# A change to a kernel

A Trainium2 kernel in raw Bass. Each change is traced through the code before it is run; then its result is given, and at the end why.

## The inputs

From the reference program:

~~~python
kernel_name = 'mk_adj_preln_d2_adj_r2_287347'
_drawn_inputs = setup_inputs
def setup_inputs(seed: int=0):
    np.random.seed(seed)
    _w = jnp.asarray
    def _rec_inputs():
        import jax
        import jax.numpy as jnp
        _gk = jax.random.key(seed)
        x = -0.0005207 + 1.001 * jax.random.normal(jax.random.fold_in(_gk, 1), (4096, 128), jnp.float32)
        _w = (1.0 + jnp.arange(4096, dtype=jnp.float32)) ** (-0.5)
        _w = _w / _w.mean()
        _pij = jnp.clip(0.000488281 * _w[:, None] * _w[None, :], 0.0, 1.0)
        _a = jax.random.uniform(jax.random.fold_in(_gk, 2), (4096, 4096)) < _pij
        _af = _a.astype(jnp.float32)
        adj = _af
        return (x, adj)
    x, adj = _rec_inputs()
    def _L0_gnn_setup():
        import jax, jax.numpy as jnp
        import numpy as np
        NEG_INF = -9000000000000000.0
        NEG_SLOPE = 0.2
        key = jax.random.key(seed)
        k1, k2, k3, k4 = jax.random.split(key, 4)
        N, d_in, d_out = (4096, 128, 128)
        x = jax.random.normal(k1, (N, d_in), dtype=jnp.float32)
        adj = jax.random.randint(k2, (N, N), 0, 2).astype(jnp.float32)
        W = jax.random.normal(k3, (d_in, d_out), dtype=jnp.float32) * (1.0 / np.sqrt(d_in))
        a = jax.random.normal(k4, (2 * d_out,), dtype=jnp.float32) * (1.0 / np.sqrt(2 * d_out))
        return {'x': x, 'adj': adj, 'W': W, 'a': a}
    _L0_gnn_all = _L0_gnn_setup()
    _L0_gnn_in = {k: v for k, v in _L0_gnn_all.items() if k in ('W', 'a')}
    del _L0_gnn_all
    def _L1_gnn_setup():
        import jax, jax.numpy as jnp
        import numpy as np
        N = 4096
        D = 128
        CUTOFF = 1.0
        MU = 1.0
        SIGMA = 0.5
        def sensitivity(r, mu, sigma):
            return jnp.exp(-(1.0 / r - 1.0 / mu) ** 2 / (2.0 * sigma * sigma))
        key = jax.random.key(seed)
        k_z, k_d, k_w = jax.random.split(key, 3)
        z = jax.random.normal(k_z, (N, D), dtype=jnp.float32)
        dist_matrix = jax.random.uniform(k_d, (N, N), dtype=jnp.float32) * 2.0 + 0.05
        W = jax.random.normal(k_w, (D, D), dtype=jnp.float32)
        B = jnp.zeros((D,), dtype=jnp.float32)
        return {'z': z, 'dist_matrix': dist_matrix, 'W': W, 'B': B}
    _L1_gnn_all = _L1_gnn_setup()
    _L1_gnn_in = {k: v for k, v in _L1_gnn_all.items() if k in ('W', 'B')}
    del _L1_gnn_all
    return {'x': x, 'adj': adj, 'L0_gnn_W': _L0_gnn_in['W'], 'L0_gnn_a': _L0_gnn_in['a'], 'L1_gnn_W': _L1_gnn_in['W'], 'L1_gnn_B': _L1_gnn_in['B']}
def setup_inputs(seed=0):
    import zlib
    import numpy as np
    out = dict(_drawn_inputs(seed))
    spreads = {'L1_gnn_B': (0.0, 0.1)}
    factors = {}
    for name, (base, spread) in spreads.items():
        noise = np.random.default_rng([zlib.crc32(name.encode()), seed]).standard_normal(out[name].shape)
        drawn = base * np.exp(spread * noise) if base else spread * noise
        out[name] = jnp.asarray(drawn.astype(out[name].dtype))
    for name, factor in factors.items():
        out[name] = (out[name] * factor).astype(out[name].dtype)
    return out
~~~

## The kernel

This version passes the check below. Parts that the changes do not touch are left out, as marked.

~~~python
import concourse.bass as bass
from concourse import mybir
from contextlib import ExitStack
REDUCE_MAX = bass.bass_isa.ReduceOp.max
N, D, P = 4096, 128, 128
NB = N // P
SG = 4
HR = N // SG
KB = HR // P
CC = 4
CW = N // CC
HK = 4
CHUNKS = SG * CC * 2
AR = 6
BW = 512
E1 = D + 1
QA, AA, ONE, WH, SS, DD, TW = 0, 1, 2, 3, 131, 132, 133
GW, AQ, GQ = E1 + 1, 0, 1
# ... lines 19 to 34 left out
GE = 8
# ... lines 36 to 38 left out
LAST_PARTS = [(0, 3), (3, 6), (6, KB)]
STORES = SG - 1 + len(LAST_PARTS)
JUDGED = 6
def segments(n):
    bounds = {P} | {BW * b for b in range(1, N // BW + 1)}
    low, high = P ** 0.5, N ** 0.5
    for i in range(1, n):
        at = int((low + (high - low) * i / n) ** 2) // 8 * 8
        if all(abs(at - b) >= 16 for b in bounds):
            bounds.add(at)
    bounds = sorted(bounds)
    return [(lo // BW, lo % BW, lo % BW + hi - lo) for lo, hi in zip(bounds, bounds[1:])]
# ... lines 51 to 64 left out
ROUNDS = [slots // GE for _, slots, _, _, _ in PIECES]
LANE_SLOTS = [own for _, _, own, _, _ in PIECES]
LANE_GROUPS = [own // GE for own in LANE_SLOTS]
REST = [slots - own for _, slots, own, _, _ in PIECES]
SHARED_SLOTS = [shared for _, _, _, shared, _ in PIECES]
SHARED_ROUNDS = [(LEFT if n == HANDED else shared) // 8 for n, shared in enumerate(SHARED_SLOTS)]
SET_LANES = [lanes for _, _, _, _, lanes in PIECES]
SHARES = [n for n, shared in enumerate(SHARED_SLOTS) if shared]
TURNS = [SHARED_SLOTS[n] // SET_LANES[n] if n in SHARES else 0 for n in range(len(PIECES))]
FIRST_GROUP = [sum(LANE_GROUPS[:n]) + sum(m < n for m in SHARES) for n in range(len(PIECES))]
GROUPS = sum(LANE_GROUPS) + len(SHARES)
PIECE_OF_GROUP = [n for n, own in enumerate(LANE_GROUPS) for _ in range(own + (n in SHARES))]
SUPER_OF_GROUP = [SUPER_OF_PIECE[n] for n in PIECE_OF_GROUP]
IS_SHARED = [g == FIRST_GROUP[n] + LANE_GROUPS[n] for g, n in enumerate(PIECE_OF_GROUP)]
ROWS_OF_GROUP = [TURNS[n] if IS_SHARED[g] else GE for g, n in enumerate(PIECE_OF_GROUP)]
LAST_TURNS = ROWS_OF_GROUP[-1]
MAX_LANE = max(LANE_SLOTS)
# ... lines 82 to 120 left out
def gnn_program(nc, x, adj, w0, a0, w1, b1, out):
# ... lines 122 to 132 left out
    with ctx:
# ... lines 134 to 138 left out
        x_sb = sb("x_sb", [P, NB, D])
        pool_mem = sb("gathered_rows", [P, RING_GROUPS * GE * GW])
# ... lines 141 to 151 left out
        spread = sb("spread", [P, 2, GE * KB, LANES])
        summed = sb("summed", [P, KB, E1])
# ... lines 154 to 162 left out
        same_lane = sb("same_lane", [P, LANES, GE])
# ... lines 164 to 167 left out
        turn_of_p = sb("turn_of_p", [P, KB])
# ... lines 169 to 187 left out
        placed = sb("placed", [P, MAX_LANE // GE, P])
# ... lines 189 to 217 left out
        edge_w = sb("edge_w", [P, GE, KB])
        full = sb("full", [P, len(PIECES), 3])
        bad_v = sb("bad_v", [P, NVC])
        rden = sb("rden", [P, KB])
# ... lines 222 to 231 left out
        hub_rows = hub_w[:, 0, :, :].rearrange("p b i -> p (b i)")[:, 0:E1]
# ... lines 233 to 259 left out
        oct_words = placed[0:LANES, 1, :]
# ... lines 261 to 266 left out
        bank = [ctx.enter_context(nc.psum_tensor(f"bank{n}", [P, 512], fp32)) for n in range(8)]
# ... lines 268 to 273 left out
        def acc_of(s, t):
            return acc_bank(s, t // 3)[:, t % 3 * E1:(t % 3 + 1) * E1]
# ... lines 276 to 298 left out
        picked, removed, full_seen, placed_set, words_done, decode_step, index_set, bits_set, table_stored = (
            sem(n) for n in ("picked", "removed", "full_seen", "placed_set", "words_done", "decode_step", "index_set", "bits_set",
# ... lines 301 to 304 left out
        weight_step, spread_set, scattered, acc_read, epilogue_step, stored = (
            sem(n) for n in ("weight_step", "spread_set", "scattered", "acc_read", "epilogue_step",
# ... lines 307 to 309 left out
        shared_set, s_by_quad_set, oct_set, s_by_oct_set, quads_done, r_quad_set, merged, shared_cand_set, shared_picked, shared_removed = (
            sem(n) for n in ("shared_set", "s_by_quad_set", "oct_set", "s_by_oct_set", "quads_done", "r_quad_set", "merged", "shared_cand_set",
                             "shared_picked", "shared_removed"))
# ... lines 313 to 327 left out
        def _(sp):
# ... lines 329 to 332 left out
            def store(s):
                sp.wait_ge(acc_read, s + 1)
                sp.dma_start(out_supers[s], x_sb[:, s * KB:(s + 1) * KB, :]).then_inc(stored, 16)
            for o in range(XO):
                sp.dma_start(x_sb[:, o * BPO:(o + 1) * BPO, :], x_octants[o // 2, o % 2]).then_inc(x_loaded[o], 16)
# ... lines 338 to 353 left out
            for n, (lo, hi) in enumerate(LAST_PARTS):
                sp.wait_ge(part_finished, n + 1)
                sp.dma_start(out_supers[SG - 1][:, lo:hi, :],
                             x_sb[:, (SG - 1) * KB + lo:(SG - 1) * KB + hi, :]).then_inc(stored, 16)
            sp.wait_ge(flag_set, 1)
            general = sp.value_load(flag[0:1, 0:1])
            with sp.If(general != 0):
                sp.wait_ge(stored, 16 * STORES)
                for o in range(XO):
                    sp.dma_start(x_sb[:, o * BPO:(o + 1) * BPO, :], x_octants[o // 2, o % 2]).then_inc(g_x, 16)
# ... lines 364 to 392 left out
        def _(pool):
# ... lines 394 to 397 left out
            nc.gpsimd.tensor_scalar(offdiag[:, :], ident[:, :], -1.0, 1.0, ALU.mult, ALU.add).then_inc(code_set, 1)
# ... lines 399 to 430 left out
            def scale_rows(s):
                blocks = slice(s * KB, (s + 1) * KB)
                nc.gpsimd.tensor_tensor(scaled[:, blocks, GQ:GQ + E1], whe[:, blocks, ONE:ONE + E1],
                                        whe[:, blocks, QA:QA + 1].broadcast_to([P, KB, E1]),
# ... lines 435 to 449 left out
            for g in range(GROUPS):
# ... lines 451 to 457 left out
                for t in range(ROWS_OF_GROUP[g]):
                    at = (g - FIRST_GROUP[n]) * GE + t
                    row_of = shared_index[:, SHARES.index(n) % 2, t:t + 1] if IS_SHARED[g] else index[:, n % 3, at:at + 1]
                    pool.indirect_dma_start(
                        out=rows[:, g % RING_GROUPS * GE + t, :], out_offset=None, in_=table,
# ... lines 463 to 478 left out
            nc.gpsimd.tensor_tensor(excess[:, :], excess[:, :], signs[:, :], ALU.add).then_inc(judged, 1)
# ... lines 480 to 483 left out
        def _(pe):
# ... lines 485 to 498 left out
            def project(n):
                pe.wait_ge(hT_copied, n + 1)
                for half in range(2):
                    if n >= 1:
                        pe.wait_ge(whe_copied, 2 * n - 1 + half)
                    for b in range(2):
                        nb = 4 * n + 2 * half + b
                        last = nc.tensor.matmul(bank[6 + half][:, b * (D + 2):(b + 1) * (D + 2)], hT[:, nb * P:(nb + 1) * P],
                                                w0_sb[:, :], start=(b == 0), stop=(b == 1), skip_group_check=True)
                    last.then_inc(whe_done, 1)
            def turn_hub(i):
# ... lines 510 to 514 left out
                for half in range(2):
                    for b in range(4):
                        last = nc.tensor.matmul(bank[4 + half][:, b * P:(b + 1) * P], columns[:, 4 * half + b, :],
                                                ident_bf[:, :], start=True, stop=True, skip_group_check=True)
                    last.then_inc(hub_turned, 1)
            def turn_columns(i):
                s, c, h = chunk(i)
                to = bank[6] if s == 0 else bank[7]
# ... lines 523 to 532 left out
                for k in range(HK):
                    if s + h + k:
                        last = nc.tensor.matmul(to[:, k * P:(k + 1) * P], ring_hi[:, i % AR, k * CW:k * CW + P],
                                                ident_bf[:, :], start=True, stop=True, skip_group_check=True)
                last.then_inc(col_turned, 1)
            def pack(i):
# ... lines 539 to 548 left out
                for half in range(2):
                    to = word_bank(step, half)
                    if h == 0:
                        if step >= 2:
                            pe.wait_ge(scanned, 2 * (step - 2) + half + 1)
                        nc.tensor.matmul(to[:, :], code_w[:, 2 * c + half, :], codes[:, :], start=True, stop=False,
                                         skip_group_check=True)
                    for k in ks:
                        row_at = k % HK * CW + half * BW
                        own = k * P - half * BW
                        if i in CLEANED and 0 <= own < BW:
                            parts = [(0, own), (own + P, BW)]
                            nc.tensor.matmul(to[:, own:own + P], pack_w[:, k, :], clean[:, i % 2, k % HK, :],
                                             start=False, stop=(k == KB - 1), skip_group_check=True)
                        else:
                            parts = [(0, BW)]
                        for lo, hi in parts:
                            if hi > lo:
                                last = nc.tensor.matmul(to[:, lo:hi], pack_w[:, k, :],
                                                        ring_hi[:, i % AR, row_at + lo:row_at + hi], start=False,
                                                        stop=(k == KB - 1), skip_group_check=True)
# ... lines 570 to 575 left out
            def row_scores(s, half):
                if s == 0:
                    to = bank[4 + half]
                elif s == 1:
                    pe.wait_ge(col_w_set, 2)
                    to = bank[5 + half]
                else:
                    if half:
                        pe.wait_ge(r_rows_set, 2 * s + 1)
                    elif s == 2:
                        pe.wait_ge(shared_on_set, 2)
                    else:
                        pe.wait_ge(col_w_set, 6)
                    to = bank[7]
                for b in range(4):
                    nb = KB * s + 4 * half + b
                    last = nc.tensor.transpose(to[:, b * P:(b + 1) * P], whe[:, nb, SS:SS + 1].broadcast_to([P, P]),
                                               ident[:, :])
                last.then_inc(r_rows_done, 1)
            def hub_group(m):
                pe.wait_ge(hub_w_set, m + 1)
                if m == 0:
                    pe.wait_ge(r_quad_set, 5)
                for b in range(4):
                    last = nc.tensor.matmul(bank[7][:, 0:E1], hub_w[:, m % 2, b, :],
                                            whe[:, 4 * HUB_ORDER[m] + b, ONE:ONE + E1],
                                            start=(m + b == 0), stop=(m + b == XO + 2))
                last.then_inc(hub_added, 1)
            def place(n):
                to = bank[4] if n == 0 else bank[7]
                if n == 0:
                    pe.wait_ge(hub_kept, 2 * CC)
                elif n == 2:
                    pe.wait_ge(r_rows_set, 2 * SG)
                elif n == 4:
                    pe.wait_ge(shared_cand_set, n)
                else:
                    pe.wait_ge(col_w_set, 2 * SUPER_OF_PIECE[n] + 2)
# ... lines 614 to 619 stand in the diff
                    last = nc.tensor.matmul(to[0:sets, at:at + REST[n]], own[:, q, :],
# ... lines 621 to 632 stand in the diff
                    pe.wait_ge(bits_set, n + 1)
                pe.wait_ge(shared_placed_set, SHARES.index(n) + 1)
                if SET_LANES[n] == OL:
                    words, turns = shared_placed[0:LANES, :], turn_of_tq[0:LANES, 0:TURNS[n]]
                else:
                    words, turns = shared_placed[:, :], (turn_of_tq if TURNS[n] == KB else half_of_tq)[:, :]
                nc.tensor.matmul(to[:, SHARED_COL:SHARED_COL + TURNS[n]], words, turns, start=True, stop=True, skip_group_check=True).then_inc(shared_done, 1)
            def quad_scores(pair):
                if pair:
                    pe.wait_ge(r_quad_set, 1)
                pe.wait_ge(s_by_quad_set, 1)
                pe.wait_ge(shared_set, 7)
                if pair:
                    nc.tensor.matmul(bank[7][:, 0:KB * 32], same_pair, s_by_quad[:, KB * 32:2 * KB * 32], start=True,
                                     stop=True).then_inc(quads_done, 1)
                else:
                    nc.tensor.matmul(bank[7][:, :], same_quad,
                                     s_by_quad.rearrange("p (h o n) -> p o h n", h=2, o=2)[:, 0, :, :], start=True,
                                     stop=True).then_inc(quads_done, 1)
            def oct_scores():
                pe.wait_ge(r_quad_set, 3)
                pe.wait_ge(s_by_oct_set, 1)
                pe.wait_ge(oct_set, 4)
                nc.tensor.matmul(bank[7][:, :], same_oct, s_by_oct, start=True, stop=True).then_inc(quads_done, 1)
            def add_columns(s):
                pe.wait_ge(col_w_set, 2 * s + 2)
                pe.wait_ge(hub_square_clear, 1)
                pe.wait_ge(hub_whe_loaded, 16)
                if s == 0:
                    pe.wait_ge(r_rows_set, 4)
                    pe.wait_ge(r_slots_set, 1)
                    pe.wait_ge(shared_on_set, 1)
                elif s < SG - 1:
                    pe.wait_ge(acc_read, s)
                weights = col_weights(s)
                for t in range(KB):
                    if s == SG - 1 and t in (0, 6):
                        pe.wait_ge(scanned, 2 * (STEPS - 1) + t // 6)
                    last = nc.tensor.matmul(acc_of(s, t), weights[:, t, :], hub_whe[:, GQ:GQ + E1], start=(t % 3 == 0),
                                            stop=True, skip_group_check=True)
                last.then_inc(col_added, 1)
            def add_own(s):
                pe.wait_ge(own_w_set, s + 1)
                for t in range(KB):
                    last = nc.tensor.matmul(acc_of(s, t), own_w[:, t, :], whe[:, s * KB + t, ONE:ONE + E1], start=False,
                                            stop=True, skip_group_check=True)
                last.then_inc(own_added, 1)
            def scatter_turn(g, t):
                whole = ROWS_OF_GROUP[g] == GE
                turn = t if whole else t // 2
                at = t if whole else half_at(t)
                return nc.tensor.matmul(acc_of(SUPER_OF_GROUP[g], t), spread[:, g % 2, at * KB:(at + 1) * KB, :],
                                        rows[:, g % RING_GROUPS * GE + turn, GQ:GQ + E1], start=False, stop=True,
                                        skip_group_check=True)
            def scatter(g):
                pe.wait_ge(gathered[g % RING_GROUPS], gathered_upto(g))
                pe.wait_ge(spread_set, g + 1)
                for t in range(KB):
                    last = scatter_turn(g, t)
                last.then_inc(scattered, 1)
# ... lines 693 to 703 left out
            def spread_hub():
                pe.wait_ge(hub_rows_set, 1)
                where = ident[:, :].rearrange("p (m t) -> p t m", t=KB)
                for t in range(KB):
                    last = nc.tensor.matmul(acc_of(0, t)[0:P // KB, :], where[:, t, :], hub_rows, start=False,
                                            stop=True, skip_group_check=True)
# ... lines 710 to 718 left out
            row_scores(0, 0)
            row_scores(0, 1)
            lane_scores()
            for i in range(CHUNKS):
                pack(i)
                if chunk(i)[0] == 0 and i % 2 == 0:
                    if i == 0:
                        pe.wait_ge(r_rows_set, 2)
                    turn_hub(i)
                if chunk(i)[1] == 0:
                    turn_columns(i)
                if i == QUAD_SCORES_AT:
                    quad_scores(0)
                if i == PAIR_SCORES_AT:
                    quad_scores(1)
                if i == OCT_SCORES_AT:
                    oct_scores()
                if i in PLACE_AT:
                    place(PLACE_AT[i])
                for m in HUB_AT.get(i - 1, ()):
                    hub_group(m)
                if i == SPREAD_HUB_AT:
                    spread_hub()
                if i in ADD_COLUMNS_AT:
                    add_columns(ADD_COLUMNS_AT[i])
                if i in ADD_OWN_AT:
                    add_own(ADD_OWN_AT[i])
                for s, half in ROW_SCORES_AT.get(i, ()):
                    row_scores(s, half)
                if i in PLACE_SHARED_AT:
                    place_shared(PLACE_SHARED_AT[i])
                if i in SCATTER_AT:
# ... lines 751 to 760 stand in the diff
            scatter_last(1)
            scatter_last(2)
            scatter_last(3)
            count_bad()
            def general_transposes(tr, ev, t):
                for n in range(8):
                    if n >= 4:
                        pe.wait_ge(ev, t * 8 + n - 3)
                    for b in range(4):
                        jb = 4 * n + b
                        last = nc.tensor.transpose(bank[n % 4][:, b * P:(b + 1) * P],
                                                   g_weight[:, jb * P:(jb + 1) * P], ident[:, :])
                    last.then_inc(tr, 1)
            pe.wait_ge(flag_set, 1)
            general = pe.value_load(flag[0:1, 0:1])
            with pe.If(general != 0):
                pe.wait_ge(g_ones, 1)
                for n in range(8):
                    pe.wait_ge(g_diag, n + 1)
                    if n >= 2:
                        pe.wait_ge(g_drow_set, n - 1)
                    nc.tensor.matmul(bank[n % 2][:, :], ones, g_diag_d, start=True, stop=True).then_inc(g_drow, 1)
                pe.wait_ge(g_drow_set, 8)
                pe.wait_ge(g_w1, 16)
                with pe.Fori(0, NB) as t:
                    pe.wait_ge(g0_exp, t + 1)
                    general_transposes(g0_tr, g0_ev, t)
                    pe.wait_ge(g0_ev, t * 8 + 8)
                    for jb in range(NB):
                        last = nc.tensor.matmul(bank[4][:, 0:D], g_wT[:, jb * P:(jb + 1) * P], whe[:, jb, WH:WH + D],
                                                start=(jb == 0), stop=(jb == NB - 1))
                    last.then_inc(g0_mm, 1)
# ... lines 793 to 807 left out
        def _(act):
# ... lines 809 to 817 left out
            def normalise(o):
# ... lines 819 to 822 left out
                for b in range(o * BPO, (o + 1) * BPO):
                    last = nc.scalar.activation(hn_block(b), x_sb[:, b, :], ACT.Identity, bias=shift[:, b:b + 1],
# ... lines 825 to 897 left out
            for i in range(CHUNKS):
# ... lines 899 to 918 left out
                if i == HUB_ROWS_AT:
                    act.wait_ge(hub_added, XO)
                    nc.scalar.activation(hub_rows, bank[7][:, 0:E1], ACT.Copy).then_inc(hub_rows_set, 1)
# ... lines 922 to 958 left out
        def _(dve):
# ... lines 960 to 963 left out
            for n in range(7):
                w = 1 << n
                mask(nc.vector.tensor_scalar(iota[:, w:2 * w], iota[:, 0:w], float(w), None, ALU.add), 2 + n)
# ... lines 967 to 970 left out
            mask(nc.vector.tensor_tensor(part_of[:, :], part_mod[:, 0:1], quarter_of[:, :], ALU.add), 14)
            nc.vector.tensor_scalar(ident[:, :], iota[:, :], part_of[:, :], None, ALU.is_equal).then_inc(ident_set, 1)
            dve.wait_ge(ident_set, 1)
            nc.vector.tensor_reduce(lane_of_p[:, :], ident[:, :].rearrange("p (l j) -> p l j", j=KB), AX.X,
                                    ALU.add).then_inc(mask_step, 1)
            nc.vector.tensor_reduce(turn_of_p[:, :], ident[:, :].rearrange("p (l j) -> p j l", j=KB), AX.X,
                                    ALU.add).then_inc(mask_step, 1)
            nc.vector.tensor_reduce(bit_of_m[:, :], ident[:, :].rearrange("p (k l) -> p k l", k=KB), AX.X,
                                    ALU.add).then_inc(mask_step, 1)
            nc.vector.tensor_reduce(lane_of_m[:, :], ident[:, :].rearrange("p (k l) -> p l k", k=KB), AX.X,
                                    ALU.add).then_inc(mask_step, 1)
            dve.wait_ge(mask_step, 18)
            nc.vector.tensor_copy(same_lane[:, :, :], lane_of_m[:, :].rearrange("p (l o) -> p l o", o=1).broadcast_to(
                [P, LANES, GE])).then_inc(masks_set, 1)
            dve.wait_ge(small_set, 3)
            def moments(o):
                blocks = range(o * BPO, (o + 1) * BPO)
                dve.wait_ge(x_loaded[o], 16)
                for b in blocks:
                    last = nc.vector.bn_stats(stats[:, b, :], x_sb[:, b, :])
# ... lines 991 to 1010 left out
            def scale_rows(s):
# ... lines 1012 to 1014 left out
                nc.vector.tensor_tensor(scaled[:, blocks, GQ:GQ + E1], whe[:, blocks, ONE:ONE + E1],
                                        whe[:, blocks, QA:QA + 1].broadcast_to([P, KB, E1]),
                                        ALU.mult).then_inc(rows_scaled_v, 1)
            def clear_diagonal(i):
                dve.wait_ge(checked_v, DVE_CHECKED.index(i) + 1)
                dve.wait_ge(code_set, 1)
                own = diagonal_of(i)
                nc.vector.tensor_tensor(own, own, offdiag[:, :].rearrange("p (o n) -> p o n", o=1).broadcast_to([P, HK, P]),
# ... lines 1023 to 1031 left out
            def scan(step):
                s, c, _ = chunk(2 * step)
                n = next(m for m, piece in enumerate(PIECES) if step in piece[0])
# ... lines 1035 to 1038 left out
                for half in range(2):
                    for at, (b, lo, hi) in enumerate(mine):
                        if b == 2 * c + half:
                            last = nc.vector.max(cand[:, at * 8:(at + 1) * 8], word_bank(step, half)[:, lo:hi])
                    last.then_inc(scanned, 1)
            def pick(n):
# ... lines 1045 to 1047 left out
                if n:
                    dve.wait_ge(merged, n)
                    dve.wait_ge(placed_set, n)
# ... lines 1051 to 1064 left out
                gs = LANE_GROUPS[n]
                if gs:
                    if n:
                        dve.wait_ge(words_done, n)
                    nc.vector.tensor_tensor(
                        placed[:, 0:gs, :].rearrange("p g (l j) -> p g l j", j=GE),
                        slots[:, 0:gs * GE].rearrange("p (g o j) -> p g o j", o=1, j=GE).broadcast_to([P, gs, LANES, GE]),
                        lane_of_p[:, :].rearrange("p (o l q) -> p o l q", o=1, q=1).broadcast_to([P, gs, LANES, GE]),
                        ALU.mult).then_inc(placed_set, 1)
                nc.vector.tensor_scalar(full[:, n, 1:2], slots[:, end - 1:end], 1.0, None, ALU.mult).then_inc(full_seen, 1)
            def pick_shared(n):
# ... lines 1076 to 1087 left out
                nc.vector.tensor_tensor(merge_to.rearrange("p (q r) -> p q r", q=lanes),
                                        source[0:sets, MERGE_COL:MERGE_COL + w].rearrange("p (q r) -> p q r", q=lanes),
                                        iota[0:sets, 0:lanes].rearrange("p (q o) -> p q o", o=1).broadcast_to(
                                            [sets, lanes, REST[n]]), ALU.add).then_inc(shared_cand_set, 1)
# ... lines 1092 to 1101 left out
                if n in SHARES:
                    if lanes == OL:
                        x, own = HK, quad_of_tq[0:sets, :]
                    elif TURNS[n] == KB:
                        x, own = HK, quad_of_tq[:, :]
                    else:
                        x, own = 2 * HK, pair_of_tq[:, :]
                    if n:
                        dve.wait_ge(shared_done, SHARES.index(n))
                    nc.vector.tensor_tensor(
                        shared_placed[0:sets, :].rearrange("p (x j) -> p x j", x=x),
                        best_of[:, 0:end].rearrange("p (o j) -> p o j", o=1).broadcast_to([sets, x, end]),
                        own.rearrange("p (x o) -> p x o", o=1).broadcast_to([sets, x, end]),
# ... lines 1115 to 1117 left out
            def decode_shared(n):
# ... lines 1119 to 1136 left out
                if o >= 2:
                    m = SHARES[o - 2]
                    g = FIRST_GROUP[m] + LANE_GROUPS[m]
# ... lines 1140 to 1157 left out
            def decode(n):
                w = LANE_SLOTS[n]
                source = bank[4] if n == 0 else bank[7]
                dve.wait_ge(words_done, n + 1)
# ... lines 1162 to 1168 left out
                if n >= 3:
                    for g in range(FIRST_GROUP[n - 3], FIRST_GROUP[n - 3] + LANE_GROUPS[n - 3]):
# ... lines 1171 to 1173 left out
                if n >= 3:
                    dve.wait_ge(weight_step, 2 * (FIRST_GROUP[n - 3] + LANE_GROUPS[n - 3]))
# ... lines 1176 to 1182 left out
            def weigh(g):
                edge_weights(g)
                spread_weights(g)
            def edge_weights(g):
                n, s = PIECE_OF_GROUP[g], SUPER_OF_GROUP[g]
                at, w = g % RING_GROUPS * GE, ROWS_OF_GROUP[g]
                mine = slice((g - FIRST_GROUP[n]) * GE, (g - FIRST_GROUP[n] + 1) * GE)
                if g == 0:
                    dve.wait_ge(r_slots_set, 1)
                    dve.wait_ge(r_quad_set, 5)
                if IS_SHARED[g]:
                    o = SHARES.index(n)
                    dve.wait_ge(shared_on_set, o + 1)
                    per = KB * HK
                    r_of = (r_quad[:, s // 2, :] if w == KB else r_pair[:, :]).rearrange("p (e n) -> p e n", n=per)
                    weight = shared_w[:, 0:w, :, :].rearrange("p e k q -> p e (k q)")
                    on = shared_on[:, o % 2, 0:w, :, :].rearrange("p e k q -> p e (k q)")
                else:
                    dve.wait_ge(bits_set, n + 1)
                    per = KB
                    r_of = r_slots[:, s * KB:(s + 1) * KB, :]
                    weight = edge_w[:, :, :]
                    on = bits[:, n % 3, mine, :]
                dve.wait_ge(gathered[g % RING_GROUPS], gathered_upto(g))
                if g >= 1:
                    dve.wait_ge(spread_set, g)
                nc.vector.tensor_tensor(weight, r_of, rows[:, at:at + w, AQ:AQ + 1].broadcast_to([P, w, per]),
                                        ALU.max).then_inc(weight_step, 1)
                dve.wait_ge(weight_step, 2 * g + 1)
                nc.vector.tensor_tensor(weight, weight, on, ALU.mult).then_inc(weight_step, 1)
            def spread_weights(g):
                w = ROWS_OF_GROUP[g]
                dve.wait_ge(weight_step, 2 * g + 2)
                if g >= 2:
                    dve.wait_ge(scattered, g - 1)
                if not IS_SHARED[g]:
                    nc.vector.tensor_tensor(
                        spread[:, g % 2, :, :],
                        edge_w[:, :, :].rearrange("p e (k o) -> p (e k) o", o=1).broadcast_to([P, GE * KB, LANES]),
                        lane_of_p[:, :].rearrange("p (o l) -> p o l", o=1).broadcast_to([P, GE * KB, LANES]),
                        ALU.mult).then_inc(spread_set, 1)
                elif w == GE:
                    nc.vector.tensor_tensor(
                        spread[:, g % 2, :, :].rearrange("p e (q c) -> p e q c", q=HK),
                        shared_w[:, :, :, :].rearrange("p e k (o c) -> p (e k) o c", o=1).broadcast_to([P, GE * KB, HK, HK]),
                        quad_of_e[:, :].rearrange("p (o q c) -> p o q c", o=1, c=1).broadcast_to([P, GE * KB, HK, HK]),
                        ALU.mult).then_inc(spread_set, 1)
                else:
                    for x in range(2):
                        last = nc.vector.tensor_tensor(
                            spread[:, g % 2, x * w * KB:(x + 1) * w * KB, :].rearrange("p e (q c) -> p e q c", q=HK),
                            shared_w[:, 0:w, :, :].rearrange("p e k (o c) -> p (e k) o c", o=1).broadcast_to(
                                [P, w * KB, HK, HK]),
                            hq_of_e[:, x * HK:(x + 1) * HK].rearrange("p (o q c) -> p o q c", o=1, c=1).broadcast_to(
                                [P, w * KB, HK, HK]), ALU.mult)
                    last.then_inc(spread_set, 1)
            def weigh_last(e):
                g, per = GROUPS - 1, KB * OL
                at = g % RING_GROUPS * GE + e
# ... lines 1242 to 1262 left out
                    dve.wait_ge(r_hub_set, 1)
                    dve.wait_ge(qa_set, 1)
                    dve.wait_ge(a_set, 1)
                dve.wait_ge(hub_kept, 2 * (next(i for i in range(0, 2 * CC, 2) if chunk(i)[1] == n // 2) // 2) + n % 2 + 1)
                if m >= 2:
                    dve.wait_ge(hub_added, m - 1)
                for b in range(4):
                    nb = 4 * n + b
                    last = nc.vector.tensor_scalar(hub_w[:, m % 2, b, :], r_hub[:, :], whe[:, nb, QA:QA + 1],
                                                   whe[:, nb, AA:AA + 1], ALU.mult, ALU.max)
                last.then_inc(hub_scaled, 1)
                dve.wait_ge(hub_scaled, m + 1)
                nc.vector.tensor_tensor(hub_w[:, m % 2, :, :], hub_w[:, m % 2, :, :], hub_mask[:, 4 * n:4 * n + 4, :],
                                        ALU.mult).then_inc(hub_w_set, 1)
            def column(i):
                s, _, h = chunk(i)
                weights = col_weights(s)
                if h == 0:
                    dve.wait_ge(r_rows_set, 2 * s + 2)
                    if s == 0:
                        dve.wait_ge(hub_whe_loaded, 16)
                    elif s == 2:
                        dve.wait_ge(hub_spread, 1)
                    else:
                        dve.wait_ge(col_added, (s + 1) // 2)
                dve.wait_ge(col_turned, 2 * s + h + 1)
                first = 1 if s + h == 0 else 0
                at = slice(h * HK * LANES, (h + 1) * HK * LANES)
                half = weights[:, :, at].rearrange("p t (k l) -> p t k l", k=HK)
                r_half = r_rows[:, :, at].rearrange("p t (k l) -> p t k l", k=HK)
                if first:
                    nc.vector.memset(half[:, :, 0:first, :], 0.0).then_inc(hub_square_clear, 1)
                source = bank[6] if s == 0 else bank[7]
                turned = source[:, :].rearrange("p (k l t) -> p t k l", k=HK, t=KB)
                nc.vector.scalar_tensor_tensor(half[:, :, first:HK, :], r_half[:, :, first:HK, :], hub_whe[:, AQ:AQ + 1],
                                               turned[:, :, first:HK, :], ALU.max, ALU.mult).then_inc(col_w_set, 1)
            def epilogue(s):
                dve.wait_ge(scattered, max(g for g in range(GROUPS) if SUPER_OF_GROUP[g] == s) + 1)
                if s == 0:
                    dve.wait_ge(hub_spread, 1)
                for n, (lo, hi) in enumerate(LAST_PARTS):
                    sums = acc_bank(s, n)[:, 0:(hi - lo) * E1].rearrange("p (t e) -> p t e", e=E1)
                    if s:
                        dve.wait_ge(acc_read, s)
                    nc.vector.reciprocal(rden[:, lo:hi], sums[:, :, 0]).then_inc(epilogue_step, 1)
                for n, (lo, hi) in enumerate(LAST_PARTS):
                    dve.wait_ge(epilogue_step, 3 * s + n + 1)
                    for t in range(lo, hi):
                        own = x_sb[:, s * KB + t, :]
                        last = nc.vector.scalar_tensor_tensor(own, acc_of(s, t)[:, 1:E1], rden[:, t:t + 1], own, ALU.mult,
                                                              ALU.add)
                last.then_inc(acc_read, 1)
            def finish_last(n):
                lo, hi = LAST_PARTS[n]
                dve.wait_ge(part_scattered, (hi + 1) // 2)
                dve.wait_ge(own_added, SG)
                dve.wait_ge(acc_read, SG - 1)
                sums = acc_bank(SG - 1, n)[:, 0:(hi - lo) * E1].rearrange("p (t e) -> p t e", e=E1)
                nc.vector.reciprocal(rden[:, lo:hi], sums[:, :, 0]).then_inc(part_inverse, 1)
                dve.wait_ge(part_inverse, n + 1)
                for t in range(lo, hi):
                    own = x_sb[:, (SG - 1) * KB + t, :]
                    last = nc.vector.scalar_tensor_tensor(own, acc_of(SG - 1, t)[:, 1:E1], rden[:, t:t + 1], own, ALU.mult,
                                                          ALU.add)
                last.then_inc(part_finished, 1)
            def set_flag():
                dve.wait_ge(bad_reduced, 1)
                nc.vector.tensor_reduce(flag[0:1, :], bank[7][0:1, 0:NBAD], AX.X, ALU.max).then_inc(flag_set, 1)
            moments(0)
            dve.wait_ge(w0T_done, 1)
            nc.vector.tensor_copy(w0T, bank[7][:, 0:D]).then_inc(w0T_copied, 1)
            moments(1)
            dve.wait_ge(wa_done, 1)
            nc.vector.tensor_copy(w0_sb[:, D:D + 2], bank[6][:, 0:2]).then_inc(wa_copied, 1)
            moments(2)
            for o in range(XO):
                deviation_inverse(o)
                if o + MOMENTS_AHEAD < XO:
                    moments(o + MOMENTS_AHEAD)
            for i in range(2):
                check(i)
            nc.vector.tensor_reduce(kq_of_m[:, :, :], ident[:, :].rearrange("p (k q c) -> p k c q", k=KB, q=HK), AX.X,
                                    ALU.add).then_inc(shared_set, 1)
            nc.vector.tensor_reduce(quad_of_m[:, :], lane_of_m[:, :].rearrange("p (q c) -> p q c", q=HK), AX.X,
                                    ALU.add).then_inc(mask_step, 1)
            nc.vector.tensor_reduce(quad_of_e[:, :], ident[:, :].rearrange("p (q j) -> p q j", q=HK), AX.X,
                                    ALU.add).then_inc(shared_set, 1)
            nc.vector.tensor_reduce(hq_of_e[:, :], ident[:, :].rearrange("p (x j) -> p x j", x=2 * HK), AX.X,
                                    ALU.add).then_inc(mask_step, 1)
            nc.vector.tensor_reduce(quad_of_tq[:, :], ident[0:32, 0:32].rearrange("p (t q) -> p q t", q=HK), AX.X,
                                    ALU.add).then_inc(mask_step, 1)
            nc.vector.tensor_reduce(turn_of_tq[:, :], ident[0:32, 0:32].rearrange("p (t q) -> p t q", q=HK), AX.X,
                                    ALU.add).then_inc(shared_set, 1)
            nc.vector.tensor_reduce(pair_of_tq[:, :], ident[0:32, 0:32].rearrange("p (u x) -> p x u", u=HK), AX.X,
                                    ALU.add).then_inc(mask_step, 1)
            nc.vector.tensor_reduce(half_of_tq[:, :], ident[0:32, 0:32].rearrange("p (u x) -> p u x", u=HK), AX.X,
                                    ALU.add).then_inc(shared_set, 1)
# ... lines 1360 to 1365 left out
            nc.vector.tensor_reduce(kc_of_m, ident[:, :].rearrange("p (k q c) -> p k c q", k=KB, q=2), AX.X,
                                    ALU.add).then_inc(oct_set, 1)
            nc.vector.tensor_reduce(oct_of_m[:, :], lane_of_m[:, :].rearrange("p (q c) -> p q c", q=2), AX.X,
                                    ALU.add).then_inc(oct_set, 1)
# ... lines 1370 to 1383 left out
            for n, (col, op, neg) in enumerate(((DD, ALU.max, False), (DD, ALU.min, True),
                                                (SS, ALU.max, False), (SS, ALU.min, True))):
                nc.vector.tensor_reduce(ends[:, n:n + 1], whe[:, :, col], AX.X, op, negate=neg).then_inc(ends_step, 1)
            nc.vector.tensor_tensor(sd_sum[:, :], whe[:, :, SS], whe[:, :, DD], ALU.add).then_inc(sd_set, 1)
# ... lines 1388 to 1405 left out
            for i in range(2, CHUNKS):
# ... lines 1407 to 1410 left out
                if i == 2:
                    scale_rows(1)
                    scale_rows(2)
                if i == CLEARED:
                    clear_diagonal(i)
                if i == 5:
                    dve.wait_ge(pair_done, 1)
                    dve.wait_ge(a_set, 1)
                    nc.vector.scalar_tensor_tensor(w_self[:, :], pair_ii[:, :], 1.0, whe[:, :, AA], ALU.max,
                                                   ALU.mult).then_inc(self_set, 1)
                    dve.wait_ge(r_rows_set, 2)
                    dve.wait_ge(s_slots_done, 1)
                    nc.vector.tensor_copy(r_hub[:, :].rearrange("p (l t) -> p l t", t=KB),
                                          r_rows[:, :, 0:LANES].rearrange("p t l -> p l t")).then_inc(r_hub_set, 1)
                    dve.wait_ge(self_set, 1)
                if i in DECODE_AT:
                    decode(DECODE_AT[i])
                    pick_shared(DECODE_AT[i])
                if i in DECODE_SHARED_AT:
                    decode_shared(DECODE_SHARED_AT[i])
                if chunk(i - 1)[1] == 0:
                    column(i - 1)
                if i in SCAN_AT:
                    scan(SCAN_AT[i])
                if i in PICK_AT:
                    pick(PICK_AT[i])
                if i in CLEANED and i >= 2 * CC + 2:
                    clean_diagonal(i)
                if i in CHECK_LATE:
                    check(CHECK_LATE[i])
                for m in HUB_AT.get(i, ()):
                    hub(m)
                if i in WEIGH_AT:
# ... lines 1444 to 1453 stand in the diff
            weigh(8)
            weigh_last(0)
            weigh_last(1)
            weigh_last(2)
            finish_last(0)
            weigh_last(3)
            finish_last(1)
            finish_last(2)
            set_flag()
            dve.wait_ge(flag_set, 1)
            general = dve.value_load(flag[0:1, 0:1])
            with dve.If(general != 0):
                nc.vector.memset(ones, 1.0).then_inc(g_ones, 1)
                for n in range(8):
                    if n >= 1:
                        dve.wait_ge(g_drow, n)
                    nc.vector.tensor_tensor(g_diag_d.rearrange("p (k i) -> p k i", k=GB),
                                            ident[:, :].rearrange("p (o i) -> p o i", o=1).broadcast_to([P, GB, P]),
                                            whe[:, GB * n:GB * (n + 1), DD:DD + 1].broadcast_to([P, GB, P]),
                                            ALU.mult).then_inc(g_diag, 1)
                dve.wait_ge(g_drow_set, 8)
                dve.wait_ge(g_b1, 16)
                dve.wait_ge(g_x, 16 * XO)
                with dve.Fori(0, NB) as t:
                    def step(ins, n):
                        ins.then_inc(g0_vec, 1)
                        dve.wait_ge(g0_vec, G0_STEPS * t + n)
                    dve.wait_ge(g_loaded, t * 16 + 16)
                    step(nc.vector.tensor_scalar(g_score.rearrange("p (s k q) -> p s q k", s=SG, k=KB),
                                                 g_adj.rearrange("p (s q k) -> p s q k", s=SG, k=KB),
                                                 0.0, MASKED, ALU.is_le, ALU.mult), 1)
                    own = g_score[:, bass.ds(t * P, P)]
                    step(nc.vector.tensor_tensor(own, own, offdiag[:, :], ALU.mult), 2)
                    step(nc.vector.tensor_tensor(g_score, g_score, row, ALU.add), 3)
                    step(nc.vector.tensor_scalar(s_tile[:, :], whe[:, bass.ds(t, 1), SS], 1.0, None, ALU.mult), 4)
                    step(nc.vector.tensor_reduce(top[:, :], g_score, AX.X, ALU.max), 5)
                    step(nc.vector.tensor_scalar(g_score, g_score, s_tile[:, :], None, ALU.add), 6)
                    step(nc.vector.scalar_tensor_tensor(g_score, g_score, SLOPE, g_score, ALU.mult, ALU.max), 7)
                    step(nc.vector.tensor_tensor(top_s[:, :], top[:, :], s_tile[:, :], ALU.add), 8)
# ... lines 1493 to 1496 left out
                    step(nc.vector.reciprocal(rden[:, 0:1], den[:, :]), 11)
                    dve.wait_ge(g0_mm, t + 1)
                    step(nc.vector.scalar_tensor_tensor(x1_tile, bank[4][:, 0:D], rden[:, 0:1],
                                                        x_sb[:, bass.ds(t, 1), :], ALU.mult, ALU.add), 12)
                    step(nc.vector.bn_stats(stats[:, 0, :], x1_tile), 13)
                    nc.vector.tensor_scalar(x_sb[:, bass.ds(t, 1), :], x1_tile, 1.0, None, ALU.mult).then_inc(g0_vec, 1)
# ... lines 1503 to 1508 left out
                    step(nc.vector.tensor_tensor(msg[:, bass.ds(t, 1), :], bank[6][:, 0:D], b1_sb, ALU.add), 18)
                with dve.Fori(0, NB) as t:
# ... lines 1511 to 1515 left out
                    step(nc.vector.tensor_tensor(g_weight, g_adj, g_wT, ALU.add), 2)
# ... lines 1517 to 1530 left out
                    step(nc.vector.tensor_tensor(g_out, bank[4][:, 0:D], x_sb[:, bass.ds(t, 1), :],
                                                 ALU.add), 6)
# ... lines 1533 to 1546 left out
~~~

## The check

Each version is built for the chip and then run in the instruction-level simulator with its race detector on. The run must end, and the outputs must be finite and agree with the reference within bounds. A version can fail by a data race, a semaphore race, a deadlock, NaN or inf, wrong values, a read of memory that it has not written, or a refusal by the build. The simulator fills memory that was never written with NaN and refuses most reads of bytes that still belong to an earlier tile. The race detector takes semaphore waits and drains, with what follows from them, as order. Queue order serves between TensorE's matmuls and transposes, except in the row-tile case below; on another engine it does not order a compute instruction's write after an earlier compute instruction's read, whatever the distance. It also counts as data races, when nothing orders them, two engines on one PSUM bank and 32-partition quadrant, reads included; two matmuls from different row tiles of one tiling mode into one bank and quadrant; and two Pool instructions in which different Q7 cores both read or both write the same 16 partitions, the cores being counted from each operand's start partition. A wait on an engine's compute instruction covers its earlier compute instructions. Most reads of SBUF or PSUM bytes last written under another tensor's name are refused, padding included.

## Change 1, to the kernel above

~~~diff
--- before.py
+++ after.py
@@ -614,6 +614,12 @@
                 pe.wait_ge(picked, sum(ROUNDS[:n + 1]))
                 pe.wait_ge(shared_set, 7)
                 pe.wait_ge(oct_set, 4)
+                if LANE_GROUPS[n]:
+                    pe.wait_ge(placed_set, n + 1)
+                    for g in range(LANE_GROUPS[n]):
+                        last = nc.tensor.matmul(to[:, g * GE:(g + 1) * GE], placed[:, g, :], turn_of_p[:, :],
+                                                start=True, stop=True, skip_group_check=True)
+                    last.then_inc(words_done, 1)
                 own, sets = (own_oct, LANES) if SET_LANES[n] == OL else (own_lane, 32)
                 for q in range(SET_LANES[n]):
                     at = MERGE_COL + q * REST[n]
@@ -621,12 +627,6 @@
                                             slots[:, LANE_SLOTS[n]:LANE_SLOTS[n] + REST[n]],
                                             start=True, stop=True, skip_group_check=True)
                 last.then_inc(merged, 1)
-                if LANE_GROUPS[n]:
-                    pe.wait_ge(placed_set, n + 1)
-                    for g in range(LANE_GROUPS[n]):
-                        last = nc.tensor.matmul(to[:, g * GE:(g + 1) * GE], placed[:, g, :], turn_of_p[:, :],
-                                                start=True, stop=True, skip_group_check=True)
-                    last.then_inc(words_done, 1)
             def place_shared(n):
                 to = bank[4] if n == 0 else bank[7]
                 if LANE_GROUPS[n]:
@@ -751,10 +751,10 @@
                     scatter(SCATTER_AT[i])
                 if i in PLACE_BEHIND:
                     place(PLACE_BEHIND[i])
+            scatter(7)
+            place(4)
             add_columns(SG - 1)
-            place(4)
             place_shared(4)
-            scatter(7)
             add_own(SG - 1)
             scatter(8)
             scatter_last(0)
@@ -1444,10 +1444,9 @@
                     weigh(WEIGH_AT[i])
                 if i in EPILOGUE_AT:
                     epilogue(EPILOGUE_AT[i])
-            edge_weights(7)
+            weigh(7)
             scan(STEPS - 1)
             pick(4)
-            spread_weights(7)
             pick_shared(4)
             decode_shared(4)
             epilogue(2)
~~~

### Trace

1. The hunks:
 - `place(n)`: the `placed` x `turn_of_p` matmuls with `words_done` move ahead of the `own` x `slots` matmuls with `merged`. Both write `to` (bank 4 for n=0, bank 7 otherwise).
 - PE tail: `scatter(7)` and `place(4)` move ahead of `add_columns(3)`. This touches accumulator banks, bank 7 and `spread`.
 - DVE tail: `spread_weights(7)` joins `edge_weights(7)` before `scan(15)` and `pick(4)`. This touches `spread[:, 1]`, `edge_w` or `shared_w`, and `spread_set`.

2. Could the tail deadlock?
 - `scatter(7)` waits for `spread_set` 8. `weigh(7)` supplies it after `weight_step` 16 and `scattered` 6 (g-1).
 - Scatters of groups 0 to 5 are issued in the PE loop, before the tail.
 - `scan(15)` needs words that `pack(31)` made inside the loop. `place(4)` needs `picked` from `pick(4)` and `shared_cand_set` 4 from an earlier `pick_shared(3)`.
 - `add_columns(3)` needs `scanned` 30 at t=0 and 31 at t=6, both from scans that precede `pick(4)`.
 - `pick_shared(4)` needs the place, which no longer stands behind `add_columns(3)`. No cycle appears.

3. Does `scatter(7)` before `add_columns(3)` disturb sums? `add_columns` opens banks with `start=(t % 3 == 0)`, so a super 3 scatter ahead of it would be lost.
 - `PIECES` is left out. The score tables say that shared groups use `r_quad[:, s // 2]` for s=0 and 2, `r_pair` for s=1, and the oct form for the last group.
 - `epilogue(2)` precedes `weigh(8)`, so group 8 is not in super 2, and `epilogue(2)` right behind group 7 fits group 7 being super 2's closing group.
 - If so, its banks were opened by `add_columns(2)`. The table that would settle it is not printed, so this place is only probably sound.

4. Does the early `spread_weights(7)` overwrite anything live? It writes `spread[:, 1]`, last read by `scatter(5)`, and `scattered` 6 covers that. `weigh(8)` later waits for `spread_set` 8 before it rewrites weights. This closes.

5. Inputs of the moved words matmuls: `placed` is set by `pick(n)` with `placed_set`, and the wait for n+1 moved with the block. `turn_of_p` comes from the mask steps, under waits that still stand ahead. `slots` is rewritten by `pick(n+1)` only after `merged` n+1, and `placed` only after `words_done` n+1. Both operand hazards are still covered.

6. What did `words_done` promise before? The merge matmuls were issued first and TensorE matmuls complete in program order, so `words_done` n+1 also meant that every merge write into the bank had ended. After the change it fires after the last of `LANE_GROUPS[n]` words matmuls, and `SET_LANES[n]` merge matmuls follow into the same bank.

7. Who reads on `words_done`? `decode(n)`: `source = bank[4] if n == 0 else bank[7]`, then `dve.wait_ge(words_done, n + 1)`.
 - First trip, n=0: PE writes `bank[4][:, 0:GE]` and on, and increments `words_done` to 1. It then writes `bank[4][0:sets, MERGE_COL...]`, with `sets` either `LANES` or 32, starting at partition 0.
 - DVE passes at 1 and decodes words from bank 4 over the partitions, quadrant 0 among them.
 - Middle trip, n=2: `words_done` 3 releases `decode(2)` on bank 7 while merge writes go to bank 7, quadrant 0. Columns are disjoint, but the PSUM page of the Trainium skill makes bank x quadrant the unit of collision, whatever the address.

8. Could another wait order them? The loop runs `decode(DECODE_AT[i])` and then `pick_shared(DECODE_AT[i])`, so any `merged` wait in `pick_shared(n)` comes after the decode. `pick(n)` waits only for `merged` n, the previous piece's count. On PE, no wait for `bits_set` stands before the merge loop; that wait appears only in `place_shared`, `pe.wait_ge(bits_set, n + 1)`, which keeps its own bank write behind the decode. Lines 1162 to 1168 are left out; no printed line has a wait for `merged` n+1 before the decode's read.

9. Last trip, n=4: no `decode(4)` is called in the tail, which fits `LANE_GROUPS[4]` = 0, so the swap would not matter there. Pieces 0 to 3 carry the exposure, the first already at n=0.

10. Weighing: the decode's PSUM read and the merge matmuls, on DVE and PE in one bank and quadrant, have no ordering in the printed lines. This is met inside the main loop, before the tail changes. The group 7 question is second and only possible. The forecast is a PSUM bank conflict reported as a data race at the first decode.

Verdict before the run: it fails with a data race (chance of passing: 7 in 100).

### Result

The version failed with a data race.

~~~text
PsumBankConflict: PSUM bank conflict (core 0): DVE READ(bank4) and the earlier PE WRITE(bank4) both use PSUM bank 4, partitions 0-31, and nothing orders them: the earlier instruction is PE instruction #213 and engine DVE is only synchronized with PE instructions through #209.
Prior Instruction I-1083 :  PE Matmult out=[dt.float32@bank4_set+112:[[512, 32], [1, 16]]] in=[dt.float32@slots_set+16:[[32, 128], [1, 16]], dt.float32@own_lane_set+96:[[128, 128], [1, 32]]] start_tensor_calc=True stop_tensor_calc=True tile_size=(128, 32) tile_position=(0, 0)  update:S[merged]++1
Current Instruction I-2699 : DVE TensorCopy wait:S[words_done]>=1 out=[dt.int32@words_i_set:[[16, 128], [1, 16]]] in=[dt.float32@bank4_set:[[512, 128], [1, 16]]]  update:S[decode_step]++1
~~~

## Trying a fix

Steps 6 to 8 found it: at n=0, I-2699 passes `words_done` 1 and reads `bank4`, while merge matmul I-1083, writing partitions 0-31, increments only `merged`. PE #213 is past the synchronized #209. `decode(n)` must also wait for `merged` n+1, on every bank.

~~~diff
--- before.py
+++ after.py
@@ -1160,4 +1160,5 @@
                 source = bank[4] if n == 0 else bank[7]
                 dve.wait_ge(words_done, n + 1)
+                dve.wait_ge(merged, n + 1)
                 if n:
                     dve.wait_ge(index_set, n)
~~~

Each `place(n)` increments `merged` once, behind its last merge matmul, so count n+1 ends all its writes before the decode reads. Those matmuls wait for nothing from `decode(n)`, so no cycle arises. The matmul order and both tail moves stay. The remaining risk is the tail: `scatter(7)` must belong to super 2, and `place(4)` now reuses bank 7 before `add_columns(3)`, though `picked` covers the earlier DVE reads. A pass is likely. Chance of passing: 87 in 100.

The patched version passed the check.

The pass, in the simulator and not on a chip, confirms the cure: the decode's read now follows every merge write of its piece, which the shared bank and quadrant require. The words-first order and both tail moves stay, and the whole version passed with them, though no hunk was tested alone. Given up is any overlap of `decode(n)` with the merge matmuls: as before the change, the decode starts only after both groups, so the words-first order no longer releases it any earlier. The older `words_done` wait is now redundant beside the new one. No other printed place needs mending.

## Why change 1 failed

By the check's rule, a TensorE write and a VectorE read in one PSUM bank and 32-partition quadrant need an order, even with disjoint columns. Before the change the merge matmuls were issued first, and a wait on an engine's compute instruction covers its earlier compute instructions.

A chip can be harmed: the Trainium skill's PSUM page says that such accesses at once raise `PSUM_COLLISION`, and that colliding readers mostly get wrong data. Whether the two would overlap in time here was not run.

The trace in hindsight. The forecast before the first run was right. Steps 6 to 8 decided it and hold: the place, the first trip and the kind of failure were all named before the run.

Step 3 rested on the left-out piece table and a guess that group 7 closes super 2. The patched version keeps `scatter(7)` ahead of `add_columns(SG - 1)` and passed with values within bounds, so the order as a whole is sound under the check; the piece table itself stays unprinted. The same pass bears out step 2's finding of no deadlock. Step 8 left lines 1162 to 1168 open; the message shows that no wait there covered the merge write. Step 9's inference that `LANE_GROUPS[4]` is 0 stays unprinted.

To carry over. When matmuls into one PSUM bank are reordered on TensorE, check each access on another engine, read or write, that waits on the semaphore of the group moved forward: that wait no longer covers the group now behind it, and disjoint columns in the same bank and quadrant do not help.
